# Software-pipelining the shared-expert loop of the routing phase: operand splits moved off the critical path on the Vector and Scalar engines

A Trainium2 kernel in raw Bass, reviewed for correctness before it was run.

## The reference

~~~python
import numpy as np
import jax
import jax.numpy as jnp
def _softmax(x, axis=-1):
    return jax.nn.softmax(x, axis=axis)
def _gelu(x):
    return jax.nn.gelu(x, approximate=True)
def _silu(x):
    return jax.nn.silu(x)
def _sigmoid(x):
    return jax.nn.sigmoid(x)
def _layernorm(x, axis=-1, eps=1e-05):
    m = jnp.mean(x, axis=axis, keepdims=True)
    v = jnp.var(x, axis=axis, keepdims=True)
    return (x - m) / jnp.sqrt(v + eps)
def _scatter_add(tgt, idx, src, axis=0):
    return tgt.at[idx].add(src)
def _segment_sum(src, seg, n):
    return jax.ops.segment_sum(src, seg, n)
kernel_name = 'mk_macaron_d1_jaxref_r4_ee4b0e'
def setup_inputs(seed: int=0):
    np.random.seed(seed)
    _w = jnp.asarray
    def _L0_attn_setup():
        import jax, jax.numpy as jnp
        import numpy as np
        D_MODEL = 256
        N_HEADS = 16
        KEY_DIM = D_MODEL // 2
        VAL_DIM = D_MODEL
        HEAD_QK = KEY_DIM // N_HEADS
        HEAD_V = VAL_DIM // N_HEADS
        PROJ_LR = 32
        GATE_LR = 64
        EPS = 1e-05
        key = jax.random.key(seed)
        ks = jax.random.split(key, 16)
        s = 0.02
        B, T = (4, 256)
        return {'x': jax.random.normal(ks[0], (B, T, D_MODEL), jnp.float32), 'mu_x': jax.random.normal(ks[1], (D_MODEL,), jnp.float32) * s, 'W_x1': jax.random.normal(ks[2], (D_MODEL, 5 * PROJ_LR), jnp.float32) * s, 'W_x2': jax.random.normal(ks[3], (D_MODEL, 5, PROJ_LR), jnp.float32) * s, 'x_bias': jax.random.normal(ks[4], (5, D_MODEL), jnp.float32) * s, 'W_r': jax.random.normal(ks[5], (D_MODEL, KEY_DIM), jnp.float32) * s, 'W_w1': jax.random.normal(ks[6], (D_MODEL, GATE_LR), jnp.float32) * s, 'W_w2': jax.random.normal(ks[7], (GATE_LR, KEY_DIM), jnp.float32) * s, 'b_w2': jax.random.normal(ks[8], (KEY_DIM,), jnp.float32) * s, 'W_k': jax.random.normal(ks[9], (D_MODEL, KEY_DIM), jnp.float32) * s, 'W_v': jax.random.normal(ks[10], (D_MODEL, VAL_DIM), jnp.float32) * s, 'W_g': jax.random.normal(ks[11], (D_MODEL, VAL_DIM), jnp.float32) * s, 'u': jax.random.normal(ks[12], (N_HEADS, HEAD_QK), jnp.float32) * s, 'gn_w': jnp.ones((VAL_DIM,), jnp.float32), 'gn_b': jnp.zeros((VAL_DIM,), jnp.float32), 'W_o': jax.random.normal(ks[13], (VAL_DIM, D_MODEL), jnp.float32) * s}
    _L0_attn_in = _L0_attn_setup()
    def _L0_ffn_setup():
        import jax, jax.numpy as jnp
        import numpy as np
        S, B, D = (256, 2, 256)
        E, TOPK = (15, 3)
        F = 256
        FS = 512
        def _uinit(k, shape, out_dim):
            std = out_dim ** (-0.5)
            return jax.random.uniform(k, shape, jnp.float32, -std, std)
        key = jax.random.key(seed)
        ks = jax.random.split(key, 10)
        return {'x': jax.random.normal(ks[0], (S, B, D), jnp.float32), 'gate_w': jax.random.normal(ks[1], (E, D), jnp.float32) * D ** (-0.5), 'fc1_w': _uinit(ks[2], (E, 2 * F, D), 2 * F), 'fc1_b': _uinit(ks[3], (E, 2 * F), 2 * F), 'geglu_mult': jnp.ones((E, F), jnp.float32), 'fc2_w': _uinit(ks[4], (E, D, F), D), 'fc2_b': _uinit(ks[5], (E, D), D), 's_fc1_w': _uinit(ks[6], (2 * FS, D), 2 * FS), 's_fc1_b': _uinit(ks[7], (2 * FS,), 2 * FS), 's_geglu_mult': jnp.ones((FS,), jnp.float32), 's_fc2_w': _uinit(ks[8], (D, FS), D), 's_fc2_b': _uinit(ks[9], (D,), D)}
    _L0_ffn_in = _L0_ffn_setup()
    _d = {'L0_attn_x': _L0_attn_in['x'], 'L0_attn_mu_x': _L0_attn_in['mu_x'], 'L0_attn_W_x1': _L0_attn_in['W_x1'], 'L0_attn_W_x2': _L0_attn_in['W_x2'], 'L0_attn_x_bias': _L0_attn_in['x_bias'], 'L0_attn_W_r': _L0_attn_in['W_r'], 'L0_attn_W_w1': _L0_attn_in['W_w1'], 'L0_attn_W_w2': _L0_attn_in['W_w2'], 'L0_attn_b_w2': _L0_attn_in['b_w2'], 'L0_attn_W_k': _L0_attn_in['W_k'], 'L0_attn_W_v': _L0_attn_in['W_v'], 'L0_attn_W_g': _L0_attn_in['W_g'], 'L0_attn_u': _L0_attn_in['u'], 'L0_attn_gn_w': _L0_attn_in['gn_w'], 'L0_attn_gn_b': _L0_attn_in['gn_b'], 'L0_attn_W_o': _L0_attn_in['W_o'], 'L0_ffn_gate_w': _L0_ffn_in['gate_w'], 'L0_ffn_fc1_w': _L0_ffn_in['fc1_w'], 'L0_ffn_fc1_b': _L0_ffn_in['fc1_b'], 'L0_ffn_geglu_mult': _L0_ffn_in['geglu_mult'], 'L0_ffn_fc2_w': _L0_ffn_in['fc2_w'], 'L0_ffn_fc2_b': _L0_ffn_in['fc2_b'], 'L0_ffn_s_fc1_w': _L0_ffn_in['s_fc1_w'], 'L0_ffn_s_fc1_b': _L0_ffn_in['s_fc1_b'], 'L0_ffn_s_geglu_mult': _L0_ffn_in['s_geglu_mult'], 'L0_ffn_s_fc2_w': _L0_ffn_in['s_fc2_w'], 'L0_ffn_s_fc2_b': _L0_ffn_in['s_fc2_b']}
    _x0 = _d['L0_attn_x']
    _d['L0_attn_x'] = jax.random.normal(jax.random.fold_in(jax.random.key(seed), 1), (1, 4096, 256), dtype=_x0.dtype)
    del _x0
    return _d
def reference(L0_attn_x, L0_attn_mu_x, L0_attn_W_x1, L0_attn_W_x2, L0_attn_x_bias, L0_attn_W_r, L0_attn_W_w1, L0_attn_W_w2, L0_attn_b_w2, L0_attn_W_k, L0_attn_W_v, L0_attn_W_g, L0_attn_u, L0_attn_gn_w, L0_attn_gn_b, L0_attn_W_o, L0_ffn_gate_w, L0_ffn_fc1_w, L0_ffn_fc1_b, L0_ffn_geglu_mult, L0_ffn_fc2_w, L0_ffn_fc2_b, L0_ffn_s_fc1_w, L0_ffn_s_fc1_b, L0_ffn_s_geglu_mult, L0_ffn_s_fc2_w, L0_ffn_s_fc2_b):
    def _L0_attn_ref(x, mu_x, W_x1, W_x2, x_bias, W_r, W_w1, W_w2, b_w2, W_k, W_v, W_g, u, gn_w, gn_b, W_o):
        import jax, jax.numpy as jnp
        import numpy as np
        D_MODEL = 256
        N_HEADS = 16
        KEY_DIM = D_MODEL // 2
        VAL_DIM = D_MODEL
        HEAD_QK = KEY_DIM // N_HEADS
        HEAD_V = VAL_DIM // N_HEADS
        PROJ_LR = 32
        GATE_LR = 64
        EPS = 1e-05
        B, T, D = x.shape
        shifted = jnp.pad(x, ((0, 0), (1, 0), (0, 0)))[:, :T]
        delta = shifted - x
        low = jnp.tanh((x + delta * mu_x) @ W_x1).reshape(B, T, 5, PROJ_LR)
        mus = jnp.einsum('blnr,dnr->blnd', low, W_x2) + x_bias
        xr, xw, xk, xv, xg = [x + delta * mus[:, :, i] for i in range(5)]
        r = (xr @ W_r).reshape(B, T, N_HEADS, HEAD_QK)
        w = (jnp.tanh(xw @ W_w1) @ W_w2 + b_w2).reshape(B, T, N_HEADS, HEAD_QK)
        k = (xk @ W_k).reshape(B, T, N_HEADS, HEAD_QK)
        v = (xv @ W_v).reshape(B, T, N_HEADS, HEAD_V)
        g = xg @ W_g
        w = -jnp.exp(w)
        def step(S, inp):
            r_t, k_t, v_t, w_t = inp
            o_t = jnp.einsum('bhk,bhkv->bhv', r_t, S) + jnp.einsum('bhk,hk,bhk,bhv->bhv', r_t, u, k_t, v_t)
            S = jnp.exp(w_t)[..., None] * S + k_t[..., :, None] * v_t[..., None, :]
            return (S, o_t)
        S0 = jnp.zeros((B, N_HEADS, HEAD_QK, HEAD_V), x.dtype)
        xs = tuple((jnp.moveaxis(t, 1, 0) for t in (r, k, v, w)))
        _, o = jax.lax.scan(step, S0, xs)
        o = jnp.moveaxis(o, 0, 1)
        mean = o.mean(-1, keepdims=True)
        var = o.var(-1, keepdims=True)
        o = ((o - mean) * jax.lax.rsqrt(var + EPS)).reshape(B, T, VAL_DIM)
        o = (o * gn_w + gn_b) * (g * jax.nn.sigmoid(g))
        return o @ W_o
    def _L0_ffn_ref(x, gate_w, fc1_w, fc1_b, geglu_mult, fc2_w, fc2_b, s_fc1_w, s_fc1_b, s_geglu_mult, s_fc2_w, s_fc2_b):
        import jax, jax.numpy as jnp
        import numpy as np
        S, B, D = (256, 2, 256)
        E, TOPK = (15, 3)
        F = 256
        FS = 512
        def _uinit(k, shape, out_dim):
            std = out_dim ** (-0.5)
            return jax.random.uniform(k, shape, jnp.float32, -std, std)
        s, b, d = x.shape
        xt = x.reshape(-1, d)
        T = xt.shape[0]
        logits = xt @ gate_w.T
        scores = jax.nn.softmax(logits, axis=-1)
        topk_w, topk_idx = jax.lax.top_k(scores, TOPK)
        topk_w = topk_w / (jnp.sum(topk_w, axis=-1, keepdims=True) + 1e-20)
        comb = jnp.zeros((T, E), xt.dtype).at[jnp.arange(T)[:, None], topk_idx].add(topk_w)
        h = jnp.einsum('td,efd->etf', xt, fc1_w) + fc1_b[:, None, :]
        xh, g = (h[..., :F], h[..., F:])
        a = jax.nn.gelu(g, approximate=False) * xh * geglu_mult[:, None, :]
        yexp = jnp.einsum('etf,edf->etd', a, fc2_w) + fc2_b[:, None, :]
        y = jnp.einsum('etd,te->td', yexp, comb)
        hs = xt @ s_fc1_w.T + s_fc1_b
        xs, gs = (hs[..., :FS], hs[..., FS:])
        as_ = jax.nn.gelu(gs, approximate=False) * xs * s_geglu_mult
        ys = as_ @ s_fc2_w.T + s_fc2_b
        return (y + ys).reshape(s, b, d)
    x = L0_attn_x
    x = x + 0.5 * _L0_ffn_ref(_layernorm(x, axis=-1), L0_ffn_gate_w, L0_ffn_fc1_w, L0_ffn_fc1_b, L0_ffn_geglu_mult, L0_ffn_fc2_w, L0_ffn_fc2_b, L0_ffn_s_fc1_w, L0_ffn_s_fc1_b, L0_ffn_s_geglu_mult, L0_ffn_s_fc2_w, L0_ffn_s_fc2_b)
    x = x + _L0_attn_ref(_layernorm(x, axis=-1), L0_attn_mu_x, L0_attn_W_x1, L0_attn_W_x2, L0_attn_x_bias, L0_attn_W_r, L0_attn_W_w1, L0_attn_W_w2, L0_attn_b_w2, L0_attn_W_k, L0_attn_W_v, L0_attn_W_g, L0_attn_u, L0_attn_gn_w, L0_attn_gn_b, L0_attn_W_o)
    x = x + 0.5 * _L0_ffn_ref(_layernorm(x, axis=-1), L0_ffn_gate_w, L0_ffn_fc1_w, L0_ffn_fc1_b, L0_ffn_geglu_mult, L0_ffn_fc2_w, L0_ffn_fc2_b, L0_ffn_s_fc1_w, L0_ffn_s_fc1_b, L0_ffn_s_geglu_mult, L0_ffn_s_fc2_w, L0_ffn_s_fc2_b)
    return x
_drawn_inputs = setup_inputs
def setup_inputs(seed=0):
    import zlib
    import numpy as np
    out = dict(_drawn_inputs(seed))
    spreads = {'L0_attn_gn_w': (1.0, 0.6),
     'L0_attn_gn_b': (0.0, 0.8),
     'L0_ffn_geglu_mult': (1.0, 0.6),
     'L0_ffn_s_geglu_mult': (1.0, 0.6)}
    factors = {'L0_attn_mu_x': 8.0,
     'L0_attn_W_x1': 7.526,
     'L0_attn_W_x2': 7.593,
     'L0_attn_x_bias': 8.0,
     'L0_attn_W_w1': 8.0,
     'L0_attn_W_w2': 8.0,
     'L0_attn_b_w2': 42.102,
     'L0_attn_u': 8.0,
     'L0_ffn_fc1_b': 8.0,
     'L0_ffn_s_fc1_b': 8.0}
    for name, (base, spread) in spreads.items():
        noise = np.random.default_rng([zlib.crc32(name.encode()), seed]).standard_normal(out[name].shape)
        drawn = base * np.exp(spread * noise) if base else spread * noise
        out[name] = jnp.asarray(drawn.astype(out[name].dtype))
    for name, factor in factors.items():
        out[name] = (out[name] * factor).astype(out[name].dtype)
    return out
~~~

## The kernel before

This version passed the check below.

Parts that the change does not touch are left out, as marked.

~~~python
import concourse.bass as bass
from concourse import mybir
from contextlib import ExitStack, contextmanager
FP32 = mybir.dt.float32
BF16 = mybir.dt.bfloat16
FP32R = mybir.dt.float32r
I32 = mybir.dt.int32
U32 = mybir.dt.uint32
ALU = mybir.AluOpType
ACT = mybir.ActivationFunctionType
AX = mybir.AxisListType.X
P = 128
T = 4096
D = 256
KD = D // P
E = 15
TOPK = 3
F = 256
KF = F // P
FS = 512
KFS = FS // P
H = 16
DK = 8
DV = 16
LR = 32
GL = 64
EPS = 1e-5
NT = T // P
C = 512
NC = T // C
TC = C // P
NB = T * TOPK // P + E
NB += -NB % 4
NQ = NB // 4
W1 = KD * 2 * F + 2 * KF
NBIAS = E * D + D
B2, BS2 = 0, E * D
MIX_R, MIX_W, MIX_K, MIX_V, MIX_G = range(5)
# ... lines 39 to 60 left out
def macaron_kernel(nc, x, mu_x, W_x1, W_x2, x_biasT, W_r, W_w1, W_w2, b_w2, W_k, W_v, W_g, u, gn_w, gn_b,
# ... lines 62 to 65 left out
    with ctx:
        def dram(name, shape, dt):
            return nc.dram_tensor(name, shape, dt, kind="Internal").ap()
        def sb(name, shape, dt=FP32, scope=ctx):
            return scope.enter_context(nc.sbuf_tensor(name, shape, dt))
        def ps(name, shape, dt=FP32, scope=ctx):
            return scope.enter_context(nc.psum_tensor(name, shape, dt))
        def sem(name):
            in_use.append(nc.alloc_semaphore(name=name))
# ... lines 75 to 98 left out
        s_fill = nc.alloc_semaphore(name="fill")
        turn_experts = sb("turn_experts", [1, NQ], I32)
        def phase_norm():
# ... lines 102 to 109 left out
            with ExitStack() as sc:
# ... lines 111 to 135 left out
                def _(sp):
# ... lines 137 to 164 left out
                    for p in range(2):
                        sp.wait_ge(s_xnout[p], 16 * (NC // 2))
                @block.gpsimd
                def _(pool):
# ... lines 169 to 189 left out
                def _(dve):
# ... lines 191 to 195 left out
                    def turn(h, p, c, prev):
# ... lines 197 to 208 left out
                        for j in range(TC):
                            last = dve.tensor_scalar(xn[p][:, j, :], xin[:, bass.ds(c * TC + j, 1), :], mv[p][:, j, 0:1],
                                                     rs[p][:, j:j + 1], ALU.subtract, ALU.mult)
                        last.then_inc(s_norm, 1)
                        if prev:
# ... lines 214 to 216 left out
                    for n in range(3):
                        if n:
                            ch.link(dve.tensor_tensor(braw[:, :], braw[:, :], bpart[:, n - 1, :], ALU.subtract))
                        dve.tensor_copy(bpart[:, n, :], braw[:, :]).then_inc(s_bpart, 1)
                        dve.wait_ge(s_bpart, n + 1)
                    turn(0, 1, 1, (0, 0))
                    with dve.Fori(1, NC // 2) as h, ch.turns(h - 1, NC // 2 - 1, 2 * 2):
                        turn(h, 0, 2 * h, (h - 1, 1))
                        turn(h, 1, 2 * h + 1, (h, 0))
                    take(NC // 2 - 1, 1)
                @block.scalar
                def _(act):
                    def take(h, p):
# ... lines 230 to 232 left out
                        after(act, s_lg, c - 1)
                        act.activation(xT[p][:, :, :], psT[p][:, :, :], ACT.Copy).then_inc(s_xT, 1)
                        act.wait_ge(s_xT, c + 1)
                        act.dma_start(xnT_v[:, :, bass.ds(c * C, C)], xT[p][:, :, :]).then_inc(s_xTout[p], 16)
                    def turn(h, p, c, prev):
# ... lines 238 to 246 left out
                    for p in range(2):
                        act.wait_ge(s_xTout[p], 16 * (NC // 2))
                    act.wait_ge(s_dummy, 16 * 3)
                @block.tensor
                def _(pe):
                    pe.wait_ge(s_ident, 2)
                    pe.wait_ge(s_gate, 17)
                    def take(h, p):
                        c = 2 * h + p
                        pe.wait_ge(s_xT, c + 1)
                        after(pe, s_lgsb, c - 1)
                        for j in range(TC):
# ... lines 259 to 262 left out
                    def turn(h, p, c, prev):
                        if prev:
                            take(*prev)
                        pe.wait_ge(s_norm, c + 1)
                        after(pe, s_xT, c - 1)
                        for k in range(KD):
                            for j in range(TC):
# ... lines 270 to 273 left out
        def phase_experts(tag, x_src):
            with ExitStack() as we:
                w1 = sb(f"{tag}_w1", [P, E * W1], scope=we)
                w2 = sb(f"{tag}_w2", [P, E * KF * D], scope=we)
                route(tag, x_src, w1, w2)
                experts(tag, w1, w2)
        def route(tag, x_src, w1, w2):
            def s(n):
                return sem(f"{tag}r_{n}")
            s_w, s_gm, s_ws, s_ws2, s_iota, s_idx, s_fold, s_wfold = (
                s(n) for n in ("w", "gm", "ws", "ws2", "iota", "idx", "fold", "wfold"))
            s_xT = [s(f"xT{p}") for p in range(2)]
            s_xr = [s(f"xr{p}") for p in range(2)]
            s_out = [s(f"out{p}") for p in range(2)]
            s_dve, s_hot, s_rank, s_exp, s_soft, s_pos, s_scat = (
                s(n) for n in ("dve", "hot", "rank", "exp", "soft", "pos", "scat"))
            s_h, s_ge, s_a, s_y, s_acc, s_zeroed, s_whi, s_wlo, s_xhi, s_xlo, s_ahi, s_alo = (
                s(n) for n in ("h", "ge", "a", "y", "acc", "zeroed", "whi", "wlo", "xhi", "xlo", "ahi", "alo"))
            s_w1, s_routed = (s(n) for n in ("w1", "routed"))
            with ExitStack() as sc:
                def small(n, shape, dt=FP32):
                    return sb(f"{tag}_{n}", shape, dt, scope=sc)
                ws1 = w2[:, 0:KD * 2 * FS].rearrange("p (k f) -> p k f", k=KD)
                ws2 = w2[:, KD * 2 * FS:KD * 2 * FS + KFS * D].rearrange("p (k d) -> p k d", k=KFS)
                def table(at, *shape):
                    n = 1
# ... lines 300 to 308 left out
                ws1s = small("ws1s", [P, 2, KD, 2 * FS], FP32R)
                ws2s = small("ws2s", [P, 2, KFS, D], FP32R)
                xTs = [small(f"xTs{p}", [P, 2, KD, C], FP32R) for p in range(2)]
                aTs = [small(f"aTs{p}", [P, 2, KFS, C], FP32R) for p in range(2)]
                gms = small("gms", [P, KFS])
                gm = small("gm", [P, E * KF])
                bs1 = small("bs1", [P, 2 * KFS])
                rows = small("rows", [P, TOPK, NT, 2])
                xT = [small(f"xT{p}", [P, KD, C]) for p in range(2)]
                xr = [small(f"xr{p}", [P, TC, D]) for p in range(2)]
                ge = small("ge", [P, 2, C])
                aT = [small(f"aT{q}", [P, C]) for q in range(2)]
                ph = [ps(f"{tag}_ph{q}", [P, 2, C], scope=sc) for q in range(2)]
                py = ps(f"{tag}_py", [P, TC, D], scope=sc)
# ... lines 323 to 350 left out
                def _(sp):
                    def load(h, p):
                        c = 2 * h + p
                        after(sp, s_xlo, c - 1)
                        sp.dma_start(xT[p][:, :, :], xnT_v[:, :, bass.ds(c * C, C)]).then_inc(s_xT[p], 16)
                        after(sp, s_out[p], 16 * h)
                        sp.dma_start(xr[p][:, :, :], x_v[:, bass.ds(c * TC, TC), :]).then_inc(s_xr[p], 16)
# ... lines 358 to 366 left out
                    for e in range(E):
                        sp.dma_start(w2_e[:, e], fc2_wT[e].rearrange("(k p) d -> p k d", p=P)).then_inc(s_w, 16)
                    with sp.Fori(1, NC // 2) as h:
                        for p in range(2):
                            load(h, p)
                    sp.wait_ge(s_w, 16 * E)
                @block.gpsimd
                def _(pool):
# ... lines 375 to 380 left out
                    pool.wait_ge(s_idx, 1)
                    pool.wait_ge(s_fill, 16 if tag == "m1" else 32)
                    pool.wait_ge(s_pos, 2)
                    for i in range(NT):
# ... lines 385 to 396 left out
                def _(dve):
# ... lines 398 to 414 left out
                    def fold():
                        dve.wait_ge(s_ws2, 32)
                        for k in range(KFS):
                            last = dve.tensor_scalar(ws2[:, k, :], ws2[:, k, :], gms[:, k:k + 1], None, ALU.mult)
                        ch.link(last)
                        dve.tensor_copy(ws2s[:, 0, :, :], ws2[:, :, :]).then_inc(s_fold, 1)
                        dve.wait_ge(s_fold, 1)
                        dve.tensor_tensor(ws2s[:, 1, :, :], ws2[:, :, :], ws2s[:, 0, :, :].bitcast(FP32),
                                          ALU.subtract).then_inc(s_fold, 1)
                    def soften():
                        ch.link(dve.memset(keep[:, :, :], 1.0))
                        ch.link(dve.memset(keep[:, :, 0:1], 0.0))
                        ch.link(dve.memset(one_e[:, :], 1.0))
                        dve.tensor_tensor(etop[:, :, :], top[:, :, 0:TOPK].rearrange("p i j -> p j i"),
                                          bcast(top[:, :, 0], 1, TOPK), ALU.subtract)
                        dve.wait_ge(s_hot, 1)
                        dve.tensor_tensor(tmp[:, :, :], logits[:, :, :], bcast(top[:, :, 0], 2, E),
                                          ALU.subtract).then_inc(s_soft, 1)
                    def count():
                        dve.wait_ge(s_rank, 1)
# ... lines 435 to 442 left out
                        ch.link(dve.tensor_tensor_scan(endb[:, :], one_e[:, :], nblk[:, :], 0.0, ALU.mult, ALU.add))
                        ch.link(dve.tensor_tensor(off[:, :], endb[:, :], nblk[:, :], ALU.subtract))
                        ch.link(dve.tensor_scalar(off[:, :], off[:, :], float(P), None, ALU.mult))
                        ch.link(dve.tensor_tensor(inc[:, :, :], inc[:, :, :], tot[:, :, :], ALU.subtract))
                        ch.link(dve.tensor_tensor(inc[:, :, :], inc[:, :, :], bcast(off[:, :], 2, NT), ALU.add))
                        ch.link(dve.tensor_tensor(tot[:, :, :], prank[:, :].rearrange("p (i e) -> p e i", e=E),
                                                  inc[:, :, :], ALU.add))
                    def place():
                        for j in range(TOPK):
                            ch.link(dve.tensor_tensor(inc[:, :, :], hot[:, j, :, :].rearrange("p i e -> p e i"),
                                                      tot[:, :, :], ALU.mult))
                            ch.link(dve.tensor_reduce(posf[:, j, :], inc[:, :, :].rearrange("p e i -> p i e"), AX, ALU.add))
                        ch.link(dve.tensor_copy(posi[:, :, :], posf[:, :, :]))
                        dve.tensor_scalar(spot[:, :, :], posi[:, :, :], P - 1, None, ALU.bitwise_and)
                        ch.link(dve.tensor_scalar(blk[:, :, :], posi[:, :, :], 7, None, ALU.arith_shift_right))
                        dve.scalar_tensor_tensor(pos[:, :, :], spot[:, :, :], float(NB), blk[:, :, :], ALU.mult,
                                                 ALU.add).then_inc(s_pos, 1)
                    def shares():
                        dve.wait_ge(s_exp, 2)
                        ch.link(dve.tensor_reduce(soft[:, :], tmp[:, :, :], AX, ALU.add))
                        ch.link(dve.reciprocal(soft[:, :], soft[:, :]))
                        ch.link(dve.tensor_tensor(etop[:, :, :], etop[:, :, :], bcast(soft[:, :], 1, TOPK), ALU.mult))
                        ch.link(dve.tensor_reduce(soft[:, :], etop[:, :, :].rearrange("p j i -> p i j"), AX, ALU.add))
                        ch.link(dve.tensor_scalar(soft[:, :], soft[:, :], 1e-20, None, ALU.add))
                        ch.link(dve.reciprocal(soft[:, :], soft[:, :]))
                        ch.link(dve.tensor_scalar(soft[:, :], soft[:, :], 0.5, None, ALU.mult))
                        dve.wait_ge(s_idx, 1)
                        dve.tensor_tensor(rows[:, :, :, 1], etop[:, :, :], bcast(soft[:, :], 1, TOPK),
                                          ALU.mult).then_inc(s_pos, 1)
                    def blocks():
                        ch.link(dve.tensor_tensor(past[:, :, :], bcast(iota_b[:, :], 2, E),
                                                  bcast(endb[0:1, :], 1, NB), ALU.is_ge))
                        ch.link(dve.memset(block_expert[:, :], 0.0))
                        ch.link(dve.tensor_reduce(block_expert[:, 1:1 + NB], past[:, :, :], AX, ALU.add))
                        ch.link(dve.tensor_scalar(block_expert[:, :], block_expert[:, :], float(E - 1), None, ALU.min))
                        ch.link(dve.memset(packed[:, :], 0.0))
                        for q in range(6):
                            ch.link(dve.scalar_tensor_tensor(packed[:, :], block_expert[:, q:q + NB - 3:4],
                                                             float(16 ** q), packed[:, :], ALU.mult, ALU.add))
                        dve.tensor_copy(turn_experts[:, :], packed[:, :]).then_inc(s_routed, 1)
                        dve.wait_ge(s_routed, 1)
                    def residual(h, p):
                        dve.wait_ge(s_y, 2 * h + p + 1)
                        dve.wait_ge(s_xr[p], 16 * h + 16)
                        dve.scalar_tensor_tensor(xr[p][:, :, :], py[:, :, :], 0.5, xr[p][:, :, :],
                                                 ALU.mult, ALU.add).then_inc(s_acc, 1)
                    def turn(h, p, between=()):
                        c = 2 * h + p
                        dve.wait_ge(s_xhi, c + 1)
                        dve.wait_ge(s_xT[p], 16 * h + 16)
                        after(dve, s_h, (c - 1) * KFS)
                        dve.tensor_tensor(xTs[p][:, 1, :, :], xT[p][:, :, :], xTs[p][:, 0, :, :].bitcast(FP32),
                                          ALU.subtract).then_inc(s_xlo, 1)
                        after(dve, s_y, c - 1)
                        for f in range(KFS):
                            dve.wait_ge(s_ge, c * KFS + f + 1)
                            dve.scalar_tensor_tensor(
                                aT[f % 2][:, :], ph[f % 2][:, 0, :], bs1[:, f:f + 1], ge[:, f % 2, :],
                                ALU.add, ALU.mult).then_inc(s_a, 1)
                            dve.wait_ge(s_ahi, c * KFS + f + 1)
                            dve.tensor_tensor(aTs[p][:, 1, f, :], aT[f % 2][:, :], aTs[p][:, 0, f, :].bitcast(FP32),
                                              ALU.subtract).then_inc(s_alo, 1)
                            if f < len(between):
                                between[f]()
                            if f == 1 and (p or not isinstance(h, int) or h):
                                residual(h if p else h - 1, 1 - p)
                    dve.wait_ge(s_ws, 32)
                    dve.wait_ge(s_whi, 1)
                    dve.tensor_tensor(ws1s[:, 1, :, :], ws1[:, :, :], ws1s[:, 0, :, :].bitcast(FP32),
                                      ALU.subtract).then_inc(s_wlo, 1)
                    find()
                    turn(0, 0, (mark, fold, soften, count))
                    place()
                    turn(0, 1, (shares, blocks))
                    with dve.Fori(1, NC // 2) as h:
                        for p in range(2):
                            turn(h, p)
                    residual(NC // 2 - 1, 1)
                @block.scalar
                def _(act):
                    act.wait_ge(s_ws, 32)
                    act.activation(ws1s[:, 0, :, :], ws1[:, :, :], ACT.Copy).then_inc(s_whi, 1)
                    def store(h, p):
                        c = 2 * h + p
                        act.wait_ge(s_acc, c + 1)
                        act.dma_start(sum_v[:, bass.ds(c * TC, TC), :], xr[p][:, :, :]).then_inc(s_out[p], 16)
                    def turn(h, p):
                        c = 2 * h + p
                        act.wait_ge(s_xT[p], 16 * h + 16)
                        after(act, s_h, (c - 1) * KFS)
                        act.activation(xTs[p][:, 0, :, :], xT[p][:, :, :], ACT.Copy).then_inc(s_xhi, 1)
                        for f in range(KFS):
                            act.wait_ge(s_h, c * KFS + f + 1)
                            after(act, s_a, c * KFS + f - 1)
                            act.activation(ge[:, f % 2, :], ph[f % 2][:, 1, :], ACT.Gelu,
                                           bias=bs1[:, KFS + f:KFS + f + 1]).then_inc(s_ge, 1)
                            if f == 0:
                                after(act, s_y, c - 1)
                            act.wait_ge(s_a, c * KFS + f + 1)
                            act.activation(aTs[p][:, 0, f, :], aT[f % 2][:, :], ACT.Copy).then_inc(s_ahi, 1)
                        if p:
                            store(h, 0)
                        elif not isinstance(h, int) or h:
                            store(h - 1, 1)
                    turn(0, 0)
                    act.wait_ge(s_soft, 1)
                    act.activation(tmp[:, :, :], tmp[:, :, :], ACT.Exp).then_inc(s_exp, 1)
                    act.activation(etop[:, :, :], etop[:, :, :], ACT.Exp).then_inc(s_exp, 1)
                    turn(0, 1)
                    act.wait_ge(s_routed, 1)
                    act.dma_start(w1_e[:, :, KD * 2 * F:W1], fc1_bT[:, :, :]).then_inc(s_w1, 16)
                    for e in range(E):
                        act.dma_start(w1_e[:, e, 0:KD * 2 * F].rearrange("p (k f) -> p k f", k=KD),
                                      fc1_wT[e].rearrange("(k p) f -> p k f", p=P)).then_inc(s_w1, 16)
                    act.dma_start(sums_dram[1][0:T, :].rearrange("(n p) d -> p n d", p=P),
                                  bcast(zero[:, :], 1, NT)).then_inc(s_zeroed, 16)
                    with act.Fori(1, NC // 2) as h:
                        for p in range(2):
                            turn(h, p)
                    store(NC // 2 - 1, 1)
                    for p in range(2):
                        act.wait_ge(s_out[p], 8 * NC)
                    act.wait_ge(s_zeroed, 16)
                    act.wait_ge(s_w1, 16 * E + 16)
                @block.tensor
                def _(pe):
                    def ranks():
                        pe.wait_ge(s_hot, 1)
                        pe.matmul(prank[:, :], tri[:, :], many[:, :, :].rearrange("p i e -> p (i e)"), start=True,
                                  stop=True)
                        pe.matmul(ptot[:, :], ones[:, :], many[:, :, :].rearrange("p i e -> p (i e)"), start=True,
                                  stop=True).then_inc(s_rank, 1)
                    def products(dst, left, right, steps, start=True):
                        terms = [(i, j, n) for n in range(steps) for i, j in ((0, 0), (0, 1), (1, 0))]
                        for t, (i, j, n) in enumerate(terms):
                            last = pe.matmul(dst, left(i, n), right(j, n), start=start and t == 0,
                                             stop=t == len(terms) - 1)
                        return last
                    def fc1(c, p, f):
                        after(pe, s_a, c * KFS + f - 1)
                        for side in range(2):
                            lo = side * FS + f * P
                            last = products(ph[f % 2][:, side, :], lambda i, k: ws1s[:, i, k, lo:lo + P],
                                            lambda j, k: xTs[p][:, j, k, :], KD)
                        last.then_inc(s_h, 1)
                    def fc2(c, p):
                        pe.wait_ge(s_alo, (c + 1) * KFS)
                        after(pe, s_acc, c)
                        for t in range(TC):
                            pe.matmul(py[:, t, :], ones3[:, :], bias[:, BS2:NBIAS], start=True, stop=False)
                            last = products(py[:, t, :], lambda i, f: aTs[p][:, i, f, t * P:(t + 1) * P],
                                            lambda j, f: ws2s[:, j, f, :], KFS, start=False)
                        last.then_inc(s_y, 1)
                    def turn(h, p):
                        c = 2 * h + p
                        pe.wait_ge(s_xlo, c + 1)
                        for f in range(KFS):
                            fc1(c, p, f)
                            if f == 1 and (p or not isinstance(h, int) or h):
                                fc2(c - 1, 1 - p)
                            if f == 2 and isinstance(h, int) and not p:
                                ranks()
                    pe.wait_ge(s_wlo, 1)
                    turn(0, 0)
                    pe.wait_ge(s_fold, 2)
                    turn(0, 1)
                    with pe.Fori(1, NC // 2) as h:
                        for p in range(2):
                            turn(h, p)
                    fc2(NC - 1, 1)
        def experts(tag, w1, w2):
            def s(n):
                return sem(f"{tag}e_{n}")
            s_in = [s(f"in{q}") for q in range(4)]
            s_add = [s(f"add{q}") for q in range(2)]
            s_rows, s_dve, s_gidx, s_tr, s_xT, s_w1, s_h, s_ge, s_a, s_y, s_ysb, s_meta, s_pad = (
                s(n) for n in ("rows", "dve", "gidx", "tr", "xT", "w1", "h", "ge", "a", "y", "ysb", "meta", "pad"))
            with ExitStack() as sc:
                rows = sb(f"{tag}_erows", [P, NB, 2], scope=sc)
                idx = sb(f"{tag}_eidx", [P, NB], I32, scope=sc)
# ... lines 623 to 629 left out
                ge = [sb(f"{tag}_ege{p}", [P, KF, P], scope=sc) for p in range(2)]
                aT = [sb(f"{tag}_eaT{p}", [P, KF, P], scope=sc) for p in range(2)]
                apad = sb(f"{tag}_eapad", [P, 2], scope=sc)
                vpad = sb(f"{tag}_evpad", [P, 8], scope=sc)
# ... lines 634 to 644 left out
                def turns(eng, turn):
                    turn(0, True, False)
                    with eng.Fori(1, NQ - 1) as h:
                        turn(h, False, False)
                    turn(NQ - 1, False, True)
                @block.sync
                def _(sp):
                    sp.dma_start(rows[:, :, :], rows_v).then_inc(s_rows, 16)
                @block.gpsimd
                def _(pool):
# ... lines 655 to 673 left out
                    def turn(h, first, last):
                        for q in range(4):
                            b = 4 * h + q
                            if not last or q < 1:
                                gather(*at(h, q, 3))
                                padding(8 * h + 2 * q - 1)
                                fetch(*at(h, q, 3))
                            if not first or q >= 1:
                                add(*at(h, q, -1))
                                padding(8 * h + (q if last else 2 * q))
                                scatter(*at(h, q, -1))
                    for q in range(3):
# ... lines 686 to 693 left out
                def _(act):
                    def copy_w(h, q, e):
                        b = 4 * h + q
                        after(act, s_h, b - 1)
                        after(act, s_a, b - 1)
                        act.activation(apad[:, q % 2:q % 2 + 1], eps[:, :], ACT.Copy)
                        act.activation(w1s[q % 2][:, :], w1[:, bass.ds(e * W1, W1)], ACT.Copy).then_inc(s_w1, 1)
                    def copy_x(h, q):
                        b = 4 * h + q
                        act.wait_ge(s_tr, b + 1)
                        act.activation(xT[q % 2][:, :, :], pT[q % 2][:, :, :], ACT.Copy).then_inc(s_xT, 1)
                    def gelu(h, q):
                        b = 4 * h + q
                        act.wait_ge(s_h, b + 1)
                        for f in range(KF):
                            last = act.activation(ge[q % 2][:, f, :], ph[q % 2][:, KF + f, :], ACT.Gelu,
                                                  bias=w1s[q % 2][:, b1 + KF + f:b1 + KF + f + 1])
                        last.then_inc(s_ge, 1)
                    def turn(h, first, last):
                        es = experts_of(act, h, range(0 if first else 1, 4 if last else 5))
                        if first:
                            copy_w(0, 0, es[0])
                            copy_x(0, 0)
                        for q in range(4):
                            if not last or q < 3:
                                copy_w(*at(h, q, 1), es[q + 1])
                                copy_x(*at(h, q, 1))
# ... lines 721 to 723 left out
                def _(dve):
# ... lines 725 to 738 left out
                    def product(h, q):
                        b = 4 * h + q
                        dve.wait_ge(s_ge, b + 1)
                        after(dve, s_y, b - 1)
                        for f in range(KF):
                            last = dve.scalar_tensor_tensor(aT[q % 2][:, f, :], ph[q % 2][:, f, :],
                                                            w1s[q % 2][:, b1 + f:b1 + f + 1], ge[q % 2][:, f, :],
                                                            ALU.add, ALU.mult)
                        last.then_inc(s_a, 1)
                    def scale(h, q):
                        b = 4 * h + q
                        dve.wait_ge(s_y, b + 1)
                        dve.wait_ge(s_meta, b + 1)
                        dve.tensor_scalar(y[q][:, :], py[q % 2][:, :], share[q][:, 0:1], None,
                                          ALU.mult).then_inc(s_ysb, 1)
                    def turn(h, first, last):
                        for q in range(4):
                            if not last or q < 1:
                                stage(*at(h, q, 3))
                            meta(h, q)
                            product(h, q)
                            if not first or q >= 1:
                                scale(*at(h, q, -1))
                    for q in range(3):
# ... lines 763 to 766 left out
                def _(pe):
                    def turn_x(h, q):
                        b = 4 * h + q
                        pe.wait_ge(s_in[q], 16 * h + 16)
                        after(pe, s_xT, b - 1)
                        for k in range(KD):
                            last = pe.transpose(pT[q % 2][:, k, :], xn[q][:, k * P:(k + 1) * P], ident[:, :])
                        last.then_inc(s_tr, 1)
                    def fc1(h, q):
                        b = 4 * h + q
                        pe.wait_ge(s_w1, b + 1)
                        pe.wait_ge(s_xT, b + 1)
                        for f in (2, 3, 0, 1):
                            for k in range(KD):
                                last = pe.matmul(ph[q % 2][:, f, :],
                                                 w1s[q % 2][:, k * 2 * F + f * P:k * 2 * F + (f + 1) * P],
                                                 xT[q % 2][:, k, :], start=k == 0, stop=k == KD - 1)
                        last.then_inc(s_h, 1)
                    def fc2(h, q, e):
                        b = 4 * h + q
                        pe.wait_ge(s_a, b + 1)
                        after(pe, s_ysb, b - 1)
                        pe.matmul(py[q % 2][:, :], ones3[:, :], bias[:, bass.ds(e * D + B2, D)], start=True, stop=False)
                        for k in range(KF):
                            last = pe.matmul(py[q % 2][:, :], aT[q % 2][:, k, :],
                                             w2[:, bass.ds(e * (KF * D) + k * D, D)],
                                             start=False, stop=k == KF - 1)
                        last.then_inc(s_y, 1)
                    def turn(h, first, last):
                        es = experts_of(pe, h, range(0 if first else -1, 4 if last else 3))
                        for q in range(4):
                            if not last or q < 3:
                                turn_x(*at(h, q, 1))
                            fc1(h, q)
                            if not first or q >= 1:
                                fc2(*at(h, q, -1), es[q - 1])
                        if last:
# ... lines 804 to 806 left out
        def phase_attention():
# ... lines 808 to 812 left out
            S = {n: sem(f"t_{n}") for n in names}
            with ExitStack() as sc:
# ... lines 815 to 828 left out
                HS = P - H
# ... lines 830 to 887 left out
                def iterations(eng, body, ch=None, per_turn=0):
                    for it in (-1, 0, 1):
                        body(it, it % 2, True, True, it >= 0, it >= 1)
                    with eng.Fori(1, NC // 2 - 1) as h, ExitStack() as counted:
                        if ch:
                            counted.enter_context(ch.turns(h - 1, NC // 2 - 2, per_turn))
# ... lines 894 to 898 left out
                def _(sp):
# ... lines 900 to 944 left out
                    iterations(sp, body)
                    sp.wait_ge(S["o_x1"], 16 * NC)
                    for n in ("o_x2", "o_xn", "o_xnT"):
                        sp.wait_ge(S[n], 16 * NC)
                @block.gpsimd
                def _(pool):
# ... lines 951 to 1019 left out
                def _(dve):
                    dve.wait_ge(S["w"], 16 * 16)
                    dve.wait_ge(S["cst"], 7)
                    LINKS = 12
# ... lines 1024 to 1044 left out
                    def body(it, par, has_l, has_a, has_b, has_c):
# ... lines 1046 to 1078 left out
                        def centre():
                            dve.tensor_tensor(o_h, o_h, bcast(gs[:, :], 2, DV), ALU.subtract).then_inc(S["oc"], 1)
                        def variance():
                            dve.wait_ge(S["sq"], c + 1)
# ... lines 1083 to 1133 left out
                def _(act):
# ... lines 1135 to 1148 left out
                    def body(it, par, has_l, has_a, has_b, has_c):
                        a, c = it + 1, it - 1
                        pa = 1 - par
                        def repeat(t, v, src):
                            after(act, S["spread"], 16 * t + v - 3)
                            act.activation(rep[v % 4][:, :, :].rearrange("p i (h k) -> p i h k", k=DK),
                                           bcast(src[:, :, v:D:DV], 3, DK), ACT.Copy).then_inc(S["rep"], 1)
                        for v in range(16):
                            if has_b and v < 13:
# ... lines 1158 to 1160 left out
                            if has_a and v == 0:
                                after(act, S["xi"], 10 * a)
                                act.activation(yT[:, :, 0:1], yT[:, :, C:C + 1], ACT.Copy).then_inc(S["yc"], 1)
                                act.wait_ge(S["tr"], a + 1)
                                act.wait_ge(S["yc"], a + 1)
                                act.activation(yT[:, :, 1:C + 1], psX[:, :, :], ACT.Copy).then_inc(S["yT"], 1)
                            if has_a and v == 2:
                                act.preload_act_table(ACT.Tanh)
# ... lines 1169 to 1175 left out
                            if has_a and v == 5:
                                act.wait_ge(S["rps"], a + 1)
                                after(act, S["P"], 16 * (a - 1))
                                act.activation(rT[pa][:, :], psX[:, 0, :], ACT.Copy).then_inc(S["rT"], 1)
                            if has_c and v == 5:
                                act.preload_act_table(ACT.Sqrt)
# ... lines 1182 to 1184 left out
                            if has_a and v == 6:
                                act.wait_ge(S["kps"], a + 1)
                                after(act, S["kv"], 16 * (a - 1))
                                act.activation(kT[pa][:, :], psX[:, 1, :], ACT.Copy).then_inc(S["kT"], 1)
                            if has_a and v == 7:
                                act.wait_ge(S["vps"], a + 1)
                                after(act, S["bo"], a - 1)
                                act.activation(vs[pa][:, :, :], psX_tok, ACT.Copy).then_inc(S["v"], 1)
                                act.wait_ge(S["v"], a + 1)
                            if has_a and v == 8:
# ... lines 1195 to 1203 left out
                            if has_c and v == 10:
                                act.wait_ge(S["ztr"], c + 1)
                                after(act, S["o_xnT"], 16 * c)
                                act.activation(zT[:, :, :], psX[:, :, :], ACT.Copy).then_inc(S["zT"], 1)
                            if has_l and v == 10:
                                act.preload_act_table(ACT.Sqrt)
# ... lines 1210 to 1224 left out
                            if has_c and v == 14:
                                act.wait_ge(S["ntr"], c + 1)
                                act.activation(zT[:, :, :], psX[:, :, :], ACT.Copy).then_inc(S["nT"], 1)
                    norm_1(0)
                    iterations(act, body)
# ... lines 1230 to 1361 left out
        def phase_out():
# ... lines 1363 to 1365 left out
            with ExitStack() as sc:
# ... lines 1367 to 1383 left out
                def _(act):
# ... lines 1385 to 1389 left out
                    for p in range(2):
                        act.wait_ge(s_out[p], 8 * NC)
                @block.vector
                def _(dve):
# ... lines 1394 to 1407 left out
def kernel(**inputs):
# ... lines 1409 to 1428 left out
    for name, v in lay.items():
        v = _np.ascontiguousarray(v)
        arrays[f"in_{name}"] = v
        args.append(nc.dram_tensor(f"in_{name}", v.shape, _mybir.dt.from_np(v.dtype), kind="ExternalInput").ap())
    res = nc.dram_tensor("out_x", (1, T, D), _mybir.dt.float32, kind="ExternalOutput").ap()
# ... lines 1434 to 1437 left out
~~~

## The change

The shared expert's matmuls take every fp32 operand as a high and a low float32r part, made by the Scalar and Vector engines. The change takes those splits out of the per-slice chain. The split of `aT` for slice `f` now runs one step later, after the next slice's GELU and product, and the split of the next chunk's `xT` runs in the middle of the current chunk. The last two turns are peeled off the loop so that no split is issued past chunk 7, and the residual moves from `f == 1` to `f == 2`.

~~~diff
--- before.py
+++ after.py
@@ -485,39 +485,51 @@
                         dve.wait_ge(s_y, 2 * h + p + 1)
                         dve.wait_ge(s_xr[p], 16 * h + 16)
                         dve.scalar_tensor_tensor(xr[p][:, :, :], py[:, :, :], 0.5, xr[p][:, :, :],
                                                  ALU.mult, ALU.add).then_inc(s_acc, 1)
-                    def turn(h, p, between=()):
+                    def x_low(h, p):
                         c = 2 * h + p
+                        dve.wait_ge(s_xT[p], 16 * h + 16)
                         dve.wait_ge(s_xhi, c + 1)
-                        dve.wait_ge(s_xT[p], 16 * h + 16)
-                        after(dve, s_h, (c - 1) * KFS)
                         dve.tensor_tensor(xTs[p][:, 1, :, :], xT[p][:, :, :], xTs[p][:, 0, :, :].bitcast(FP32),
                                           ALU.subtract).then_inc(s_xlo, 1)
+                    def a_low(h, p, f):
+                        dve.wait_ge(s_ahi, (2 * h + p) * KFS + f + 1)
+                        dve.tensor_tensor(aTs[p][:, 1, f, :], aT[f % 2][:, :], aTs[p][:, 0, f, :].bitcast(FP32),
+                                          ALU.subtract).then_inc(s_alo, 1)
+                    def turn(h, p, between=(), last=False):
+                        c = 2 * h + p
                         after(dve, s_y, c - 1)
                         for f in range(KFS):
                             dve.wait_ge(s_ge, c * KFS + f + 1)
                             dve.scalar_tensor_tensor(
                                 aT[f % 2][:, :], ph[f % 2][:, 0, :], bs1[:, f:f + 1], ge[:, f % 2, :],
                                 ALU.add, ALU.mult).then_inc(s_a, 1)
-                            dve.wait_ge(s_ahi, c * KFS + f + 1)
-                            dve.tensor_tensor(aTs[p][:, 1, f, :], aT[f % 2][:, :], aTs[p][:, 0, f, :].bitcast(FP32),
-                                              ALU.subtract).then_inc(s_alo, 1)
+                            if f:
+                                a_low(h, p, f - 1)
+                            elif p or not isinstance(h, int) or h:
+                                a_low(h if p else h - 1, 1 - p, KFS - 1)
                             if f < len(between):
                                 between[f]()
-                            if f == 1 and (p or not isinstance(h, int) or h):
+                            if f == 1 and not last:
+                                x_low(h + p, 1 - p)
+                            if f == 2 and (p or not isinstance(h, int) or h):
                                 residual(h if p else h - 1, 1 - p)
                     dve.wait_ge(s_ws, 32)
                     dve.wait_ge(s_whi, 1)
                     dve.tensor_tensor(ws1s[:, 1, :, :], ws1[:, :, :], ws1s[:, 0, :, :].bitcast(FP32),
                                       ALU.subtract).then_inc(s_wlo, 1)
+                    x_low(0, 0)
                     find()
                     turn(0, 0, (mark, fold, soften, count))
                     place()
                     turn(0, 1, (shares, blocks))
-                    with dve.Fori(1, NC // 2) as h:
+                    with dve.Fori(1, NC // 2 - 1) as h:
                         for p in range(2):
                             turn(h, p)
+                    for p in range(2):
+                        turn(NC // 2 - 1, p, last=p == 1)
+                    a_low(NC // 2 - 1, 1, KFS - 1)
                     residual(NC // 2 - 1, 1)
                 @block.scalar
                 def _(act):
                     act.wait_ge(s_ws, 32)
@@ -525,26 +537,37 @@
                     def store(h, p):
                         c = 2 * h + p
                         act.wait_ge(s_acc, c + 1)
                         act.dma_start(sum_v[:, bass.ds(c * TC, TC), :], xr[p][:, :, :]).then_inc(s_out[p], 16)
-                    def turn(h, p):
+                    def x_high(h, p):
                         c = 2 * h + p
                         act.wait_ge(s_xT[p], 16 * h + 16)
                         after(act, s_h, (c - 1) * KFS)
                         act.activation(xTs[p][:, 0, :, :], xT[p][:, :, :], ACT.Copy).then_inc(s_xhi, 1)
+                    def a_high(h, p, f):
+                        c = 2 * h + p
+                        if f == 0:
+                            after(act, s_y, c - 1)
+                        act.wait_ge(s_a, c * KFS + f + 1)
+                        act.activation(aTs[p][:, 0, f, :], aT[f % 2][:, :], ACT.Copy).then_inc(s_ahi, 1)
+                    def turn(h, p, last=False):
+                        c = 2 * h + p
                         for f in range(KFS):
                             act.wait_ge(s_h, c * KFS + f + 1)
                             after(act, s_a, c * KFS + f - 1)
                             act.activation(ge[:, f % 2, :], ph[f % 2][:, 1, :], ACT.Gelu,
                                            bias=bs1[:, KFS + f:KFS + f + 1]).then_inc(s_ge, 1)
-                            if f == 0:
-                                after(act, s_y, c - 1)
-                            act.wait_ge(s_a, c * KFS + f + 1)
-                            act.activation(aTs[p][:, 0, f, :], aT[f % 2][:, :], ACT.Copy).then_inc(s_ahi, 1)
+                            if f:
+                                a_high(h, p, f - 1)
+                            elif p or not isinstance(h, int) or h:
+                                a_high(h if p else h - 1, 1 - p, KFS - 1)
+                            if f == 1 and not last:
+                                x_high(h + p, 1 - p)
                         if p:
                             store(h, 0)
                         elif not isinstance(h, int) or h:
                             store(h - 1, 1)
+                    x_high(0, 0)
                     turn(0, 0)
                     act.wait_ge(s_soft, 1)
                     act.activation(tmp[:, :, :], tmp[:, :, :], ACT.Exp).then_inc(s_exp, 1)
                     act.activation(etop[:, :, :], etop[:, :, :], ACT.Exp).then_inc(s_exp, 1)
@@ -555,11 +578,14 @@
                         act.dma_start(w1_e[:, e, 0:KD * 2 * F].rearrange("p (k f) -> p k f", k=KD),
                                       fc1_wT[e].rearrange("(k p) f -> p k f", p=P)).then_inc(s_w1, 16)
                     act.dma_start(sums_dram[1][0:T, :].rearrange("(n p) d -> p n d", p=P),
                                   bcast(zero[:, :], 1, NT)).then_inc(s_zeroed, 16)
-                    with act.Fori(1, NC // 2) as h:
+                    with act.Fori(1, NC // 2 - 1) as h:
                         for p in range(2):
                             turn(h, p)
+                    for p in range(2):
+                        turn(NC // 2 - 1, p, last=p == 1)
+                    a_high(NC // 2 - 1, 1, KFS - 1)
                     store(NC // 2 - 1, 1)
                     for p in range(2):
                         act.wait_ge(s_out[p], 8 * NC)
                     act.wait_ge(s_zeroed, 16)
~~~

## The check

The check is the build for the chip, then a run in the instruction-level simulator with its race detector on. The run must end, and the outputs must be finite and agree with the reference within bounds. The ways it can end:

A. it passes
B. a data race: two accesses to the same memory (SBUF, PSUM or DRAM) that nothing orders, a PSUM bank conflict among them
C. a semaphore race: a wait that different increments can meet, or an increment or clear that is not ordered with a wait and can change what the wait sees
D. deadlock or hang: instructions wait on each other for ever, whether the build finds the cycle, the simulator stops, or the run times out
E. NaN or inf turns up in an output or on the way
F. wrong values: finite, but they differ from the reference by more than the check allows
G. a read of memory that was never written or still holds another tile's data, or an access out of bounds
H. the build refuses the kernel: no space, an operand or instruction that the hardware rules do not allow, or a check of the builder such as low-precision accumulation
I. the chip stops the program with an error

## The review, before the run

Constants: `NC = 8`, `KFS = 4`. Below, c is the chunk, f the slice and p = c % 2.

**Counts.**
- `x_high` and `x_low` run for chunk 0 up front. Turn c then makes chunk c+1, since `x_low(h + p, 1 - p)` gives c = 2h+1 or 2h+2. The last turn makes none, so there are 8 of each.
- `a_high` and `a_low` run 3 times in turn 0, 4 times in turns 1 to 7, and once at the end, which is 32. The last `fc2` waits for `s_alo` ≥ 32.
- `Fori(1, NC // 2 - 1)` covers h = 1, 2, and h = 3 is unrolled.

**Deadlock.**
- `fc2(c-1)` sits in PE turn c after `fc1(c,1)` and needs `a_low(c-1,3)`. That needs only gelu and product (c,0), hence `fc1(c,0)`.
- `residual(c-1)` at f = 2 needs that `fc2`, which PE issues before `fc1(c,2)`.
- `x_high(c+1)` needs the xT load of c+1, queued behind the xr load of c. That load waits for `store(c-2)`, issued at the end of ACT turn c-1.
- `load(1,0)` issues xT before its `s_out` wait. `blocks()` runs before `x_low(1,0)`, so a sync-queue wait on `s_routed` would be met. Some of that queue is not shown.

**xTs and xT.** DVE lost `after(dve, s_h, (c - 1) * KFS)`. `x_high` still has it, and `x_low` waits on `s_xhi`, so PE's reads of chunk c-2 are ordered. The reload of xT waits on `s_xlo`, which also covers ACT's read.

**aTs.** Turn c starts with `after(dve, s_y, c - 1)`, and `a_high` has the same wait at f == 0. The delayed slice 3 goes to the other parity, guarded one turn earlier. Safe.

**ph, ge, py.** Gelu and fc1 keep `after(..., s_a, c * KFS + f - 1)`, and fc2 keeps `after(pe, s_acc, c)`. ACT and DVE read different banks of ph. Safe.

**aT: least trust.** There are still two buffers, `aT[f % 2]`, but `a_low` now runs one step late.
- The read of a product is ordered: `a_low(f)` waits on `s_ahi`, and ACT waited on `s_a`.
- ACT's read before the overwrite is ordered too, because `a_low(f-1)` waited on `s_ahi` before product f+1.
- DVE's own read is the doubtful one. Step f runs product(f), then `a_low(f-1)`, which reads `aT[(f-1) % 2]`. The next product, f+1, writes `aT[(f+1) % 2]`, the same buffer.
- Product f+1 waits for gelu(f+1). ACT and PE had by then observed only `s_a` ≥ c*KFS + f, which is product(f-1). The only semaphore `a_low` raises is `s_alo`, and only `fc2` waits on it.

So program order alone separates that read from the write. In the old order, `a_low(f+1)` stood before product f+2 and waited on `s_ahi` for a value that needs product(f+1) to have completed. With in-order completion, that also proved `a_low(f)` finished, so the old WAR was covered.

In turn 0, and up to `blocks()` in turn 1, the `ch.link` waits between slices hide the gap. The first bare pair is chunk 1: `a_low(0,1,1)` reads `aT[1]`, `residual(0,0)` follows without any wait that covers it, and product f = 3 writes `aT[1]`. Every later turn repeats this.

Whether the detector counts program order on one engine as ordering for a WAR is the open question. The kernel suggests not: in the attention phase ACT copies out column C of `yT` and then runs `act.wait_ge(S["yc"], a + 1)` before overwriting that column, a wait whose visible purpose is a same-engine WAR. The Trainium skill's VectorE page says the drain between two Vector instructions is not a data-visibility fence, though its measurement is of read-after-write. A third `aT` buffer, or a DVE wait on `s_alo`, would close it.

**Numerics, shapes, space.** The arithmetic is the same, and there are no new tiles or dtypes.

Chances: A 0.38, B 0.53, C 0.02, D 0.04, E 0.005, F 0.01, G 0.005, H 0.01, I 0.00.

Forecast: B

## The result

The version failed with a data race.

~~~text
RaceCondition: Single-core race (core 0)
WRITE(m1_aT1) without proper synchronization with prior op READ(m1_aT1) which is DVE instruction #264, but this WRITE is only synchronized with DVE instructions through #261.
Prior Instruction I-1199 : DVE TensorTensor wait:S[m1r_ahi]>=6 out=[dt.float32r@m1_aTs1_set+2560:[[4096, 128], [1, 512]]] in=[dt.float32@m1_aT1_set:[[512, 128], [1, 512]], dt.float32@m1_aTs1_set+512:[[4096, 128], [1, 512]]] op=AluOpType.subtract  update:S[m1r_alo]++1
Current Instruction I-1204 : DVE TensorScalarPtr wait:S[m1r_ge]>=8 out=[dt.float32@m1_aT1_set:[[512, 128], [1, 512]]] in=[dt.float32@m1_ph1_set:[[1024, 128], [1, 512]], dt.float32@m1_bs1_set+3:[[8, 128], [1, 1]], dt.float32@m1_ge_set+512:[[1024, 128], [1, 512]]] op0=AluOpType.add reverse0=False op1=AluOpType.mult reverse1=False apply_transpose=False is_tensor_scalar_addr=False is_scalar_tensor_tensor=True is_tensor_tensor_scan=False negate_second_output=False  update:S[m1r_a]++1
~~~

## The repair

A later version passed the same check. Against the failing version:

~~~diff
--- before.py
+++ after.py
@@ -495,18 +495,19 @@
                     def a_low(h, p, f):
                         dve.wait_ge(s_ahi, (2 * h + p) * KFS + f + 1)
                         dve.tensor_tensor(aTs[p][:, 1, f, :], aT[f % 2][:, :], aTs[p][:, 0, f, :].bitcast(FP32),
                                           ALU.subtract).then_inc(s_alo, 1)
                     def turn(h, p, between=(), last=False):
                         c = 2 * h + p
                         after(dve, s_y, c - 1)
                         for f in range(KFS):
                             dve.wait_ge(s_ge, c * KFS + f + 1)
+                            after(dve, s_alo, c * KFS + f - 1)
                             dve.scalar_tensor_tensor(
                                 aT[f % 2][:, :], ph[f % 2][:, 0, :], bs1[:, f:f + 1], ge[:, f % 2, :],
                                 ALU.add, ALU.mult).then_inc(s_a, 1)
                             if f:
                                 a_low(h, p, f - 1)
                             elif p or not isinstance(h, int) or h:
                                 a_low(h if p else h - 1, 1 - p, KFS - 1)
                             if f < len(between):
                                 between[f]()
~~~

## Why

**The fault.** `aT` has two buffers, indexed `aT[f % 2]`. The change moved `a_low` one step later and left the buffers at two. Step f on the Vector engine now issues the product of f, then `a_low(h, p, f - 1)`, which reads `aT[(f - 1) % 2]`. The next product, f + 1, writes that same buffer. Outside the helper calls of the first turns, no semaphore wait between that read and that write covers the read.

**The two instructions.**
- The prior one waits for `S[m1r_ahi]>=6`. In `dve.wait_ge(s_ahi, (2 * h + p) * KFS + f + 1)`, 6 means chunk 1, f = 1, so it is `a_low(0, 1, 1)`. Its output offset 2560 = 2048 + 512 is the low half of `aTs1`, slice 1.
- The current one waits for `S[m1r_ge]>=8`, which is chunk 1, f = 3. It is the product that writes `aT[1]`.

**What the write had observed.** Gelu (1,3) and `fc1(1, 1, 3)` stand behind `after(..., s_a, c * KFS + f - 1)`, here `s_a` ≥ 6, which is the product of slice 1. `residual(0, 0)` lies between the two instructions. It waits for `s_y` ≥ 1, and `fc2` of chunk 0 had waited only for `s_alo` ≥ 4. The read is the sixth `s_alo` increment.

The wait that reaches furthest into the Vector engine's own work is `dve.wait_ge(s_routed, 1)`, after the `tensor_copy` that ends `blocks()`. Then come `x_low(1, 0)`, the product of slice 2 and `a_low(0, 1, 1)`. If the counter numbers only such data instructions, these are #262, #263 and #264, and the `tensor_copy` is #261. That agrees with "through #261".

**Why not earlier.** In turn 0, and up to step 1 of turn 1, `mark`, `fold`, `soften`, `count`, `place`, `shares` or `blocks` runs between slices. Those that are shown wait on the engine's own work: `fold` and `blocks` visibly, the others if `ch.link`, whose body is left out, waits as it appears to. Step 2 of turn 1 is the first with none.

**Why the old order passed.** There, `a_low(f + 1)` came before product f + 2. Its wait on `s_ahi` required the Scalar engine to have waited on `s_a` for product f + 1, which the Vector engine had issued after `a_low(f)`. With in-order completion on that engine, `a_low(f)` was therefore known to be complete. The delay shortened that chain by one slice.

**The repair.** Its one added line is `after(dve, s_alo, c * KFS + f - 1)`, before the product. Let n = c·KFS + f. `KFS` is even, so `f % 2` equals n % 2, and the Vector engine's earlier reader of the buffer is the `a_low` of slice n − 2. That is increment n − 1 of `s_alo`, exactly the value awaited. In the failing case n = 7, and the wait is for 6.

All n − 1 of those increments come from instructions issued earlier on the same engine. The wait therefore cannot deadlock, and no later increment can meet it. It covers every trip, including the peeled turns. The body of `after` is left out above; its other uses suggest that it issues no wait for targets at or below zero.

This cures the missing order: the write now really follows the completed read. By the code, a third `aT` buffer alone would not give that order at every slice, though it was not run: at `f == 1` and `f == 3` of the later turns the read by `a_low` of slice n − 3 is issued after the product of n − 2, and by way of gelu and `fc1` the product of n has observed nothing later than that product. Indexed `f % 3`, it would also put slice 3 of one chunk and slice 0 of the next in one buffer.

**No part in it.** The repair leaves the moved x splits, the peeled last turns, the later residual and the Scalar engine's `a_high` and `x_high` as they were, and the check passed.

**Not settled.** The run stopped at the first race. That each later turn would have raised the same report follows from the code but was not run. The time that the added wait costs is not shown.

## On a chip

Probably only the checker objects: the code has one engine read `aT[1]` and later write it, with `residual(0, 0)` issued between them. At step 0 of the later turns the write follows the read with no other data instruction between. Nothing shown settles it. The Trainium skill's VectorE page reports stale data on trn2 only for same-engine read-after-write with no wait, and has no measurement of a write after a read.

## The review in hindsight

The forecast was right, and it named the exact pair: "`a_low(0,1,1)` reads `aT[1]`, `residual(0,0)` follows without any wait that covers it, and product f = 3 writes `aT[1]`."

The deciding step was to list what product f + 1 had observed by way of gelu and `fc1`, and to find that this reached only product f − 1. Comparing with the old order then showed why the earlier version had been covered: its `s_ahi` wait for slice f + 1 also proved `a_low(f)` finished. The review also saw that the helper calls in turns 0 and 1 hide the gap, which agrees with where the report fell.

It left 0.38 on a pass because it treated the detector's view of same-engine order as open. Its evidence on that point, `act.wait_ge(S["yc"], a + 1)` before the overwrite of the column just copied out, was sound and could have carried more weight. One of the two cures that it proposed, a wait on `s_alo`, is what the repair did. The other, a third `aT` buffer, would by the code not have closed the gap by itself.

## What to carry to other kernels

When a consumer is delayed by one step in a rotating-buffer loop, recount the buffers: with two of them, the delayed read lands directly before the write that reuses its buffer. Before adding a buffer, check that the write would then have observed that the delayed read is complete. Check whether the old order got its write-after-read cover as a by-product of a wait meant for something else, because moving the consumer can remove it. This race detector did not take program order on the Vector engine as order for a write after a read. Helper work between the first trips can hide the gap, so trace a trip without it.
